# A change to a kernel

A Trainium2 kernel in raw Bass. Each change is traced through the code before it is run; then its result is given, and at the end why.

## The inputs

From the reference program:

~~~python
kernel_name = 'mk_vit_tower_d1_tok_img1024_r4_2ecd1b'
~~~

The reference program's inputs, by name, type and shape:

~~~text
x: float32 [32, 96, 96, 3]
L0_tok_W_proj: float32 [256, 768]
L0_tok_b_proj: float32 [256]
L0_tok_pos_emb: float32 [36, 256]
L0_attn_Wq: float32 [256, 256]
L0_attn_Wk: float32 [256, 256]
L0_attn_Wv: float32 [256, 256]
L0_attn_Wo: float32 [256, 256]
L0_ffn_gate_w: float32 [8, 256]
L0_ffn_w1: float32 [8, 256, 704]
L0_ffn_w2: float32 [8, 704, 256]
L0_ffn_w3: float32 [8, 256, 704]
L0_ffn_sw1: float32 [256, 384]
L0_ffn_sw2: float32 [384, 256]
L0_ffn_sw3: float32 [256, 384]
~~~

## The kernel

This version passes the check below. Parts that the changes do not touch are left out, as marked.

~~~python
from contextlib import ExitStack
import concourse.bass as bass
from concourse import mybir
F32 = mybir.dt.float32
F16 = mybir.dt.float16
I32 = mybir.dt.int32
U32 = mybir.dt.uint32
ALU = mybir.AluOpType
ACT = mybir.ActivationFunctionType
AX = mybir.AxisListType
P = 128
IMAGES, SIDE, CH, PATCH = 32, 96, 3, 16
# ... lines 13 to 15 left out
D = 256
DC = D // P
PD = PATCH * PATCH * CH
PDC = PD // P
RUN = PATCH * CH
TILES = TOK // P
# ... lines 22 to 24 left out
GT = GIMG * SEQ
GROUPS = -(-IMAGES // GIMG)
GPAD = GROUPS * GT
E, HID, SHID = 8, 704, 384
# ... lines 29 to 36 left out
SW = 2 * DC * SHID + SHC * D
STAGE = 3 * D
LAST_CHUNKS = 6
WS, XS, HS = 256.0, 256.0, 16.0
PS, AS = 64.0, 64.0
# ... lines 42 to 44 left out
def vit_moe(nc, x, w_proj, b_proj, pos_emb, wq, wk, wv, wo, gate_w, w1, w2, w3, sw1, sw2, sw3, out):
    ctx = ExitStack()
    with ctx:
# ... lines 48 to 55 left out
        stage = sb("stage", [P, 2, STAGE])
# ... lines 57 to 59 left out
        wproj_nat = early[:, o:o + DC * PD].rearrange("p (c d) -> p c d", c=DC)
        qk = early[:, o:o + 2 * 6 * GT].bitcast(F16).rearrange("p (a h m q) -> p a h m q", a=2, h=2, m=6)
        o += DC * PD
        w_nat = early[:, o:o + 4 * DC * D].rearrange("p (m c d) -> p m c d", m=4, c=DC)
# ... lines 64 to 69 left out
        shared_w = sb("shared_w", [P, 2, SW], F16)
# ... lines 71 to 73 left out
        hres = sb("hres", [P, TILES, D])
# ... lines 75 to 79 left out
        wprojT = fw[:, 0:PDC * D].bitcast(F16).rearrange("p (h q) -> p h q", h=2)
        wT = fw[:, PDC * D:].bitcast(F16).rearrange("p (h m q) -> p h m q", h=2, m=4)
# ... lines 82 to 91 left out
        xh1 = early[:, free:free + 3 * D].rearrange("p (s d) -> p s d", s=3)
        bias_b = early[:, free + 3 * D:free + 4 * D]
        ident = sb("ident", [P, P])
# ... lines 95 to 97 left out
        gnat = xh2[0:E, 0, 0:D]
        gateT = sb("gateT", [P, DC, E])
# ... lines 100 to 136 left out
        bank = [ctx.enter_context(nc.psum_tensor(f"bank{i}", [P, 512], F32)) for i in range(8)]
        OP = (0, 1, 5, 6)
        S = {}
        def s(name):
            if name not in S:
# ... lines 142 to 148 stand in the diff
                  "stage_z tok_i bh_tr bh_hi bh_lo by_mm by_ev acc_init acc_add out_s pb_add").split():
            s(n)
        xv = x.rearrange("b (hp ph) w c -> (b hp) ph (w c)", ph=PATCH).rearrange("(j g) ph q -> g j ph q", g=3)
# ... lines 152 to 154 left out
        def load_patches(eng, G, W):
            for w in range(2):
                c = (2 * W + w) * RUN
                eng.dma_start(px[64 * w:64 * w + 64, W, :].rearrange("p (a r) -> p a r", a=PATCH),
                              xv[G, :, :, c:c + RUN]).then_inc(s(f"px_in{W}"), 16)
# ... lines 160 to 178 left out
        def load_chunk(eng, e, c, n, pieces):
            if not isinstance(n, int) or n >= 2:
                eng.wait_ge(s("w_lo"), n - 1)
            for parts, k, lo, hi, src in pieces:
                eng.dma_start(stage[0:parts, c % 2, lo:hi].rearrange("p (k n) -> p k n", k=k),
                              src).then_inc(s(f"stage_in{c % 2}"), 16)
        def load_expert_chunk(eng, e, c):
            n = e * 6 + c + (4 if isinstance(e, int) and e >= 6 else 0)
            load_chunk(eng, e, c, n, expert_chunk(e, c)[2])
# ... lines 188 to 230 stand in the diff
                    load_expert_chunk(sp, e, c)
            for c in range(6):
                load_expert_chunk(sp, 5, c)
            for c in range(4):
                load_chunk(sp, 6, c, 36 + c, shared_chunk(c)[2])
            for e in range(6, 8):
                for c in range(6):
                    load_expert_chunk(sp, e, c)
            sp.wait_ge(s("scat"), 16 * 2 * TILES)
            sp.dma_start(meta[:, :, :], slots_x.rearrange("(b p) d -> p b d", p=P)[:, :, D:ROW]).then_inc(s("meta_in"), 16)
            def load(b, a):
                sp.dma_start(xblk[:, a, :], slots_x[bass.ds(b * P, P), 0:D]).then_inc(s(f"x_in{a}"), 16)
            load(0, 0)
            load(1, 1)
            with sp.Fori(0, (BLOCKS - 3) // 2) as i:
                for a in (0, 1):
                    sp.wait_ge(s("bx_tr"), 2 * i + a + 1)
                    load(2 * i + a + 2, a)
            sp.wait_ge(s("bx_tr"), BLOCKS - 2)
            load(BLOCKS - 1, 0)
            sp.wait_ge(s("acc_add"), 16 * BLOCKS)
            sp.dma_start(outv, acc[0:TOK, :]).then_inc(s("out_s"), 16)
            sp.wait_ge(s("out_s"), 16)
        @block.gpsimd
        def _(pool):
            n = [0]
            def step(ins):
# ... lines 258 to 264 stand in the diff
            nc.gpsimd.memset(eps[:, :], LN_EPS)
# ... lines 266 to 273 stand in the diff
                step(nc.gpsimd.memset(even[32 * r:32 * r + HD, :], QSCALE))
                step(nc.gpsimd.memset(odd[32 * r:32 * r + HD, :], 0.0))
            step(nc.gpsimd.affine_select(out=amask[0:GT, :], in_=amask[0:GT, :], compare_op=ALU.is_ge, fill=0.0,
                                         base=0, pattern=[[1, GT]], channel_multiplier=-1))
            nc.gpsimd.affine_select(out=amask[0:GT, :].rearrange("p (i q) -> p i q", i=GIMG),
                                    in_=amask[0:GT, :].rearrange("p (i q) -> p i q", i=GIMG),
# ... lines 280 to 290 stand in the diff
            for e in range(E):
                nc.gpsimd.memset(rank[:, e:e + 1], float(E - e))
            for t in range(TILES):
# ... lines 294 to 296 left out
            nc.gpsimd.iota(tokid[:, :], pattern=[[2, TILES]], base=0, channel_multiplier=18).then_inc(s("tok_i"), 1)
            pool.wait_ge(s("pos_in"), 16 * 4)
            pool.wait_ge(s("bias_in"), 16)
# ... lines 300 to 315 stand in the diff
                for k in range(2):
                    pool.indirect_dma_start(slots_x, bass.IndirectOffsetOnAxis(slot[:, k, T:T + 1], 0),
                                            xh2[:, T, :], None).then_inc(s("scat"), 16)
            pool.wait_ge(s("acc_init"), 32 * TILES)
            pool.wait_ge(s("meta_in"), 16)
            for b in range(BLOCKS):
                if b:
                    pool.wait_ge(s("acc_add"), 16 * b)
                pool.wait_ge(s("by_ev"), b + 1)
                pool.indirect_dma_start(acc, bass.IndirectOffsetOnAxis(meta[:, b, E:E + 1].bitcast(I32), 0),
# ... lines 326 to 342 stand in the diff
                nc.scalar.activation(pxT[:, T % 2, 0, 0:512], bank[b][:, :], ACT.Copy, scale=PS).then_inc(s("px_hi"), 1)
                nc.scalar.activation(pxT[:, T % 2, 0, 512:PD], bank[b + 1][:, 0:D], ACT.Copy, scale=PS).then_inc(s("px_hi"), 1)
# ... lines 345 to 371 stand in the diff
                act.wait_ge(s("v_mm"), g + 1)
                nc.scalar.activation(vaug[0:GT, a, :, 0:HD], bank[1][0:GT, 0:D].rearrange("p (h d) -> p h d", h=HEADS),
                                     ACT.Copy, scale=1 / (XS * WS)).then_inc(s("v_ev"), 1)
            def qk_hi(g, a):
                act.wait_ge(s("qk_mm"), g + 1)
                b = bank[0][:, 0:4 * GT].rearrange("p (m q) -> p m q", m=4)
                nc.scalar.activation(qk[:, a, 0, 0:2, :], b[:, 0:2, :], ACT.Copy, scale=even[:, :])
                nc.scalar.activation(qk[:, a, 0, 2:4, :], b[:, 0:2, :], ACT.Copy, scale=odd[:, :])
                nc.scalar.activation(qk[:, a, 0, 4:6, :], b[:, 2:4, :], ACT.Copy,
                                     scale=AS / (XS * WS)).then_inc(s("qk_hi"), 1)
            def squares(g, a):
                for r in range(4):
                    act.wait_ge(s("s_mm"), 4 * g + r + 1)
                    nc.scalar.activation(probs[0:GT, a, 4 * r:4 * r + 4, :],
                                         bank[2 + r][0:GT, 0:4 * GT].rearrange("p (h q) -> p h q", h=4),
                                         ACT.Square, bias=one[0:GT, :], scale=1 / (AS * AS)).then_inc(s("sq"), 1)
            def oT_hi(g, nj):
                act.wait_ge(s("oT_mm"), g + 1)
                for c in range(DC):
                    ins = nc.scalar.activation(oT[:, 0, c, :, bass.ds(6 * g, nj)], turned_o(c, nj), ACT.Copy, scale=AS)
                ins.then_inc(s("oT_hi"), 1)
            def o_evict(g):
# ... lines 394 to 396 left out
                nc.scalar.copy(oraw, bank[6][:, 0:4 * GT].rearrange("p (i q) -> p i q", i=4)).then_inc(s("o_raw"), 1)
            def attend(g, a, e, chunks):
                start = g if isinstance(g, int) else 2
                if start >= 1:
                    o_evict(g - 1)
                if start >= 2:
                    oT_hi(g - 2, 6)
                squares(g, a)
                for c in chunks[:1]:
                    expert_hi(act, e, c)
                if start < GROUPS - 1:
                    qk_hi(g + 1, 1 - a)
                    v_ev(g + 1, 1 - a)
                for c in chunks[1:]:
                    expert_hi(act, e, c)
# ... lines 412 to 418 stand in the diff
                attend(2 * i + 1, 1, i + 1, range(0, 3))
                attend(2 * i + 2, 0, i + 1, range(3, 6))
            attend(9, 1, 5, range(0, 3))
            attend(10, 0, 5, range(3, 4))
# ... lines 423 to 425 left out
            for c in range(4, 6):
                expert_hi(act, 5, c)
            def x2_ev(T):
# ... lines 429 to 432 left out
                nc.scalar.copy(x2f[:, T % 2].rearrange("p c q -> p (c q)"), b).then_inc(s("x2_f"), 1)
                nc.scalar.activation(x2T[:, T, 0].rearrange("p c q -> p (c q)"), b, ACT.Copy,
                                     scale=XS).then_inc(s("x2_hi"), 1)
# ... lines 436 to 445 left out
            def g_act(T):
# ... lines 447 to 449 left out
                nc.scalar.activation(gate[:, 0:SHID], bank[2 * (T % 2)][:, 0:SHID], ACT.Silu,
                                     scale=1 / (XS * WS)).then_inc(s("g_act"), 1)
            def g_hi(T):
                act.wait_ge(s("g_tr"), T + 1)
                nc.scalar.activation(hidT[:, 0, 0:SHC, :].rearrange("p c q -> p (c q)"), bank[6][:, 0:SHID],
                                     ACT.Copy, scale=HS).then_inc(s("g_hi"), 1)
            def acc_init(T):
                act.wait_ge(s("y_add"), T + 1)
                for w in range(2):
                    act.dma_start(accv[T, w], hres[64 * w:64 * w + 64, T, :]).then_inc(s("acc_init"), 16)
            g_act(0)
            for T in range(TILES):
# ... lines 462 to 464 left out
                if T >= 3:
                    for c in (2 * T - 6, 2 * T - 5):
                        expert_hi(act, 6 + c // 6, c % 6)
# ... lines 468 to 471 left out
            def bx_hi(b):
                act.wait_ge(s("bx_tr"), b + 1)
                nc.scalar.activation(xT[:, 0].rearrange("p c q -> p (c q)"), bank[7][:, 0:D], ACT.Copy,
                                     scale=XS).then_inc(s("bx_hi"), 1)
            def silu(b):
                for i in range(2):
                    act.wait_ge(s(f"bg{i}"), b + 1)
                    nc.scalar.activation(gate[:, i * HALF:(i + 1) * HALF], bank[2 * i][:, 0:HALF], ACT.Silu,
                                         scale=1 / (XS * WS)).then_inc(s(f"ba{i}"), 1)
            def h_hi(b):
                act.wait_ge(s("bh_tr"), b + 1)
                nc.scalar.activation(hidT[:, 0, 0:4, :].rearrange("p c q -> p (c q)"), bank[4][:, :], ACT.Copy,
                                     scale=HS).then_inc(s("bh_hi"), 1)
                nc.scalar.activation(hidT[:, 0, 4, :], bank[5][:, 0:P], ACT.Copy, scale=HS)
                nc.scalar.activation(hidT[0:HLAST, 0, 5, :], bank[5][0:HLAST, P:2 * P], ACT.Copy,
                                     scale=HS).then_inc(s("bh_hi"), 1)
            bx_hi(0)
            with act.Fori(0, BLOCKS - 1) as b:
                silu(b)
                bx_hi(b + 1)
                h_hi(b)
            silu(BLOCKS - 1)
            h_hi(BLOCKS - 1)
# ... lines 495 to 504 stand in the diff
                    dve.wait_ge(s("px_hi"), 2 * T + i + 1)
                    ins = v.scalar_tensor_tensor(pxT[:, T % 2, 1, c0:c1], bank[b + i][:, 0:c1 - c0], PS,
                                                 pxT[:, T % 2, 0, c0:c1], ALU.mult, ALU.subtract)
                ins.then_inc(s("px_lo"), 1)
            def ln_stats(T, sfx, res, mm, psum, scale):
                h = hres[:, T, :]
                dve.wait_ge(s(mm), T + 1)
                v.scalar_tensor_tensor(h, psum, scale, h, ALU.mult, ALU.add).then_inc(s(res), 1)
                dve.wait_ge(s(res), T + 1)
                v.bn_stats(stats[:, T, :], h).then_inc(s("st" + sfx), 1)
                dve.wait_ge(s("st" + sfx), T + 1)
                v.bn_aggr(mv[:, T, :], stats[:, T, :]).then_inc(s("ag" + sfx), 1)
            def ln_apply(T, sfx, xh, dst):
                dve.wait_ge(s("sd" + sfx), T + 1)
                v.reciprocal(rstd[:, T:T + 1], std[:, T:T + 1]).then_inc(s("rs" + sfx), 1)
                dve.wait_ge(s("rs" + sfx), T + 1)
                v.tensor_scalar(dst, hres[:, T, :], mv[:, T, 0:1], rstd[:, T:T + 1], ALU.subtract,
                                ALU.mult).then_inc(s(xh), 1)
# ... lines 523 to 529 stand in the diff
            px_lo(1)
            def patch_stats(T):
                if T % 3 == 0:
                    dve.wait_ge(s("pb_add"), T // 3 + 1)
                ln_stats(T, "", "h_res", "h_mm", bank[4 + T % 2][:, 0:D], 1 / (PS * WS))
            patch_stats(0)
            for T in range(TILES + 1):
                if T < TILES:
                    ln_apply(T, "", "xh", xh1[:, T % 3, :])
                if T + 2 < TILES:
# ... lines 540 to 547 stand in the diff
                dve.wait_ge(s("qk_hi"), g + 1)
                b = bank[0][:, 0:4 * GT].rearrange("p (m q) -> p m q", m=4)
                for m, scale in enumerate((even[:, :], odd[:, :], AS / (XS * WS))):
                    ins = v.scalar_tensor_tensor(qk[:, a, 1, 2 * m:2 * m + 2, :], b[:, 2 * (m // 2):2 * (m // 2) + 2, :],
                                                 scale, qk[:, a, 0, 2 * m:2 * m + 2, :], ALU.mult, ALU.subtract)
                ins.then_inc(s("qk_lo"), 1)
            def oT_lo(g, nj):
                dve.wait_ge(s("oT_hi"), g + 1)
                for c in range(DC):
                    at = [oT[:, h, c, :, bass.ds(6 * g, nj)] for h in range(2)]
                    ins = v.scalar_tensor_tensor(at[1], turned_o(c, nj), AS, at[0], ALU.mult, ALU.subtract)
                ins.then_inc(s("oT_lo"), 1)
            def masked(g, a):
                for r in range(4):
                    dve.wait_ge(s("sq"), 4 * g + r + 1)
                    pr = probs[0:GT, a, 4 * r:4 * r + 4, :]
                    v.scalar_tensor_tensor(pr, pr, 1.0, amask[0:GT, :].unsqueeze(1).to_broadcast([GT, 4, GT]),
                                           ALU.add, ALU.mult).then_inc(s("a_rdy"), 1)
            def o_norm(g, a):
                dve.wait_ge(s("o_turn"), g + 1)
                ov = bank[7][0:GT, :].rearrange("p (h d) -> p h d", h=HEADS)
                v.tensor_scalar(zz[0:GT, a, :], ov[:, :, HD], 2 * ATT_EPS, None, ALU.add).then_inc(s("o_z"), 1)
                dve.wait_ge(s("o_z"), g + 1)
                v.reciprocal(rz[0:GT, a, :], zz[0:GT, a, :]).then_inc(s("o_r"), 1)
# ... lines 572 to 600 stand in the diff
            dve.wait_ge(s("zero_done"), 64)
            dve.wait_ge(s("tok_i"), 1)
            v.tensor_scalar(tokid[64:P, :], tokid[64:P, :], 18 * 64 - 1, None, ALU.subtract).then_inc(s("tok_i"), 1)
            dve.wait_ge(s("tok_i"), 2)
            v.tensor_copy(xh2[:, :, ROW - 1].bitcast(I32), tokid[:, :])
            def x2_lo(T):
                dve.wait_ge(s("x2_hi"), T + 1)
                v.scalar_tensor_tensor(x2T[:, T, 1].rearrange("p c q -> p (c q)"), bank[2 + T % 2][:, 0:D], XS,
                                       x2T[:, T, 0].rearrange("p c q -> p (c q)"), ALU.mult,
                                       ALU.subtract).then_inc(s("x2_lo"), 1)
            def attended_stats(T):
                ln_stats(T, "2", "op_res", "op_mm", bank[OP[T % 4]][:, 0:D], 1 / (AS * WS))
            attended_stats(0)
            for T in range(TILES + 1):
                if T < TILES:
# ... lines 616 to 625 stand in the diff
            def step(ins):
                n[0] += 1
                ins.then_inc(s("rt"), 1)
                dve.wait_ge(s("rt"), n[0])
            def bc(col):
                return col.unsqueeze(2).to_broadcast([P, TILES, E])
            incl, ends = tsum[0], csum[1]
            def choose_experts():
# ... lines 634 to 636 left out
                step(v.tensor_tensor(ldiff, lg, bc(lmax), ALU.subtract))
# ... lines 638 to 640 left out
                step(v.tensor_tensor(score, ex, bc(rsum), ALU.mult))
                step(v.tensor_reduce(w_1, score, AX.X, ALU.max))
                step(v.tensor_tensor(eq1, score, bc(w_1), ALU.is_equal))
                step(v.tensor_tensor(cand1, eq1, rank[:, :].unsqueeze(1).to_broadcast([P, TILES, E]), ALU.mult))
                step(v.tensor_reduce(best1, cand1, AX.X, ALU.max))
                step(v.tensor_tensor(sel1, cand1, bc(best1), ALU.is_equal))
                step(v.scalar_tensor_tensor(score2, sel1, -2.0, score, ALU.mult, ALU.add))
                step(v.tensor_reduce(w_2, score2, AX.X, ALU.max))
                step(v.tensor_tensor(eq2, score2, bc(w_2), ALU.is_equal))
                step(v.tensor_tensor(cand2, eq2, rank[:, :].unsqueeze(1).to_broadcast([P, TILES, E]), ALU.mult))
# ... lines 651 to 653 left out
            def slot_weights():
                v.tensor_tensor(xh2[:, :, D:D + E], score, sel1, ALU.mult).then_inc(s("rt"), 1)
                n[0] += 1
                dve.wait_ge(s("rt"), n[0])
                step(v.tensor_tensor(ps1, score, sel2, ALU.mult))
                step(v.tensor_tensor(xh2[:, :, D:D + E], xh2[:, :, D:D + E], ps1, ALU.add))
            def count_tokens():
# ... lines 661 to 669 left out
                step(v.tensor_tensor(cmp_n, incl[:, 7 + TILES, :].unsqueeze(2).to_broadcast([P, E, TILES]),
                                     thr[:, :].unsqueeze(1).to_broadcast([P, E, TILES]), ALU.is_gt))
# ... lines 672 to 675 left out
            def place_tokens():
                step(v.tensor_tensor(pos, bank[5][:, 0:TILES * E].rearrange("p (t e) -> p t e", e=E),
                                     incl[:, 7:7 + TILES, :], ALU.add))
                step(v.scalar_tensor_tensor(pos, ends[:, 7:7 + E].unsqueeze(1).to_broadcast([P, TILES, E]),
                                            float(P), pos, ALU.mult, ALU.add))
                v.tensor_tensor(ps1, pos, sel1, ALU.mult)
                step(v.tensor_tensor(ps2, pos, sel2, ALU.mult))
# ... lines 683 to 686 left out
            def blocks_experts():
                step(v.tensor_tensor(cmp_b, ends[:, 8:].unsqueeze(1).to_broadcast([P, BLOCKS, E]),
                                     bidx[:, :].unsqueeze(2).to_broadcast([P, BLOCKS, E]), ALU.is_le))
                step(v.tensor_reduce(blkf, cmp_b, AX.X, ALU.add))
                v.tensor_scalar(blk[:, :], blkf, float(E - 1), None, ALU.min).then_inc(s("blk_s"), 1)
                step(v.tensor_scalar(rblk, blkf, float(E - 1), -1.0, ALU.min, ALU.mult))
                step(v.tensor_scalar(rblk, rblk, float(E), None, ALU.add))
                step(v.tensor_tensor(onehot, rank[:, :].unsqueeze(1).to_broadcast([P, BLOCKS, E]),
                                     rblk.unsqueeze(2).to_broadcast([P, BLOCKS, E]), ALU.is_equal))
            def g_mul(T):
# ... lines 697 to 699 left out
                v.scalar_tensor_tensor(hid[:, 0:SHID], bank[2 * (T % 2) + 1][:, 0:SHID], 1 / (XS * WS), gate[:, 0:SHID],
                                       ALU.mult, ALU.mult).then_inc(s("g_mul"), 1)
            def g_lo(T):
                dve.wait_ge(s("g_hi"), T + 1)
                v.scalar_tensor_tensor(hidT[:, 1, 0:SHC, :].rearrange("p c q -> p (c q)"), bank[6][:, 0:SHID], HS,
                                       hidT[:, 0, 0:SHC, :].rearrange("p c q -> p (c q)"), ALU.mult,
                                       ALU.subtract).then_inc(s("g_lo"), 1)
            def y_add(T):
                dve.wait_ge(s("y_mm"), T + 1)
# ... lines 709 to 714 stand in the diff
                if T + 1 < TILES:
                    g_mul(T + 1)
                if T >= 3:
                    for c in (2 * T - 6, 2 * T - 5):
                        expert_lo(dve, 6 + c // 6, c % 6)
# ... lines 720 to 731 left out
            step(v.tensor_tensor(erow, meta[:, :, 0:E], onehot, ALU.mult))
            step(v.tensor_reduce(wts[:, :], erow, AX.X, ALU.add))
            def mul(b):
                for i in range(2):
                    dve.wait_ge(s(f"ba{i}"), b + 1)
                    ins = v.scalar_tensor_tensor(hid[:, i * HALF:(i + 1) * HALF], bank[2 * i + 1][:, 0:HALF],
                                                 1 / (XS * WS), gate[:, i * HALF:(i + 1) * HALF], ALU.mult, ALU.mult)
                ins.then_inc(s("bm"), 1)
            def bx_lo(b):
                dve.wait_ge(s("bx_hi"), b + 1)
                v.scalar_tensor_tensor(xT[:, 1].rearrange("p c q -> p (c q)"), bank[7][:, 0:D], XS,
                                       xT[:, 0].rearrange("p c q -> p (c q)"), ALU.mult,
                                       ALU.subtract).then_inc(s("bx_lo"), 1)
            def y_ev(b, a, added):
# ... lines 746 to 748 left out
                v.tensor_scalar(ysb[:, a, :], bank[6][:, 0:D], wts[:, bass.ds(b, 1)], 1 / (HS * WS),
                                ALU.mult, ALU.mult).then_inc(s("by_ev"), 1)
            def h_lo(b):
                dve.wait_ge(s("bh_hi"), 2 * b + 1)
                v.scalar_tensor_tensor(hidT[:, 1, 0:4, :].rearrange("p c q -> p (c q)"), bank[4][:, :], HS,
                                       hidT[:, 0, 0:4, :].rearrange("p c q -> p (c q)"), ALU.mult, ALU.subtract)
                dve.wait_ge(s("bh_hi"), 2 * b + 2)
                v.scalar_tensor_tensor(hidT[:, 1, 4, :], bank[5][:, 0:P], HS, hidT[:, 0, 4, :], ALU.mult, ALU.subtract)
                v.scalar_tensor_tensor(hidT[0:HLAST, 1, 5, :], bank[5][0:HLAST, P:2 * P], HS, hidT[0:HLAST, 0, 5, :],
                                       ALU.mult, ALU.subtract).then_inc(s("bh_lo"), 1)
# ... lines 759 to 765 left out
            with dve.Fori(0, (BLOCKS - 5) // 2) as i:
# ... lines 767 to 777 left out
                h_lo(b)
            y_ev(BLOCKS - 1, 0, 16 * (BLOCKS - 2))
# ... lines 780 to 822 stand in the diff
                                 wprojT[:, 0, k * D:(k + 1) * D], wprojT[:, 1, k * D:(k + 1) * D], k == 0, k == PDC - 1)
# ... lines 824 to 846 stand in the diff
                for m in range(2):
                    for c in range(DC):
                        for k in range(DC):
                            at = k * D + c * P
                            ins = passes(bank[0][:, (2 * m + c) * GT:(2 * m + c + 1) * GT],
                                         lambda h: wT[:, h, m, at:at + P], x[0][k], x[1][k], k == 0, k == DC - 1)
# ... lines 853 to 855 left out
                for k in range(DC):
                    ins = passes(bank[1][0:GT, 0:D], lambda h: x[h][k], wT[:, 0, 2, k * D:(k + 1) * D],
                                 wT[:, 1, 2, k * D:(k + 1) * D], k == 0, k == DC - 1)
                ins.then_inc(s("v_mm"), 1)
            def scores(g, a):
                pe.wait_ge(s("qk_lo"), g + 1)
                for r in range(4):
# ... lines 863 to 866 left out
                    ins.then_inc(s("s_mm"), 1)
# ... lines 868 to 879 left out
            def by_query(g, before):
# ... lines 881 to 883 left out
                for i in range(4):
                    ins = t.transpose(bank[7][0:GT, i * P:(i + 1) * P], oraw[:, i, :], ident[:, :])
# ... lines 886 to 892 left out
            def attend(g, a):
                start = g if isinstance(g, int) else 2
                scores(g, a)
                if start >= 1:
                    by_query(g - 1, start >= 2)
                if start < GROUPS - 1:
                    project(g + 1, 1 - a)
                values(g, a)
                if start >= 1:
                    turn_o(g - 1, 1 - a)
# ... lines 903 to 914 left out
            def oproj(T):
                if T >= 4:
                    pe.wait_ge(s("op_res"), T - 3)
                for k in range(DC):
                    ins = passes(bank[OP[T % 4]][:, 0:D], lambda h: oT[:, h, k, 2 * T:2 * T + 2, :].rearrange("p w j -> p (w j)"),
                                 wT[:, 0, 3, k * D:(k + 1) * D], wT[:, 1, 3, k * D:(k + 1) * D], k == 0, k == DC - 1)
                ins.then_inc(s("op_mm"), 1)
            def x2t(T):
                pe.wait_ge(s("xh2_s"), T + 1)
                for k in range(DC):
                    ins = t.transpose(bank[2 + T % 2][:, k * P:(k + 1) * P], xh2[:, T, k * P:(k + 1) * P], ident[:, :])
                ins.then_inc(s("x2_tr"), 1)
            def logits(T):
                pe.wait_ge(s("x2_f"), T + 1)
                for k in range(DC):
                    ins = t.matmul(bank[4][:, T * E:(T + 1) * E], x2f[:, T % 2, k, :], gateT[:, k, :],
# ... lines 931 to 943 left out
            def s_up(T):
                if T >= 2:
                    pe.wait_ge(s("g_mul"), T - 1)
                for i in range(2):
                    for k in range(DC):
                        o = (i * DC + k) * SHID
                        ins = passes(bank[2 * (T % 2) + i][:, 0:SHID], lambda h: x2T[:, T, h, k, :],
                                     shared_w[:, 0, o:o + SHID], shared_w[:, 1, o:o + SHID], k == 0, k == DC - 1)
                ins.then_inc(s("g_mm"), 1)
# ... lines 953 to 958 stand in the diff
            t.matmul(bank[5][:, P:P + TILES * E], ones[:, :], selr, start=True, stop=True).then_inc(s("pre_mm"), 1)
            def s_turn(T):
# ... lines 961 to 963 left out
                for k in range(SHC):
                    ins = t.transpose(bank[6][:, k * P:(k + 1) * P], hid[:, k * P:(k + 1) * P], ident[:, :])
                ins.then_inc(s("g_tr"), 1)
            def s_down(T):
# ... lines 968 to 970 left out
                for k in range(SHC):
                    o = 2 * DC * SHID + k * D
                    ins = passes(bank[7][:, 0:D], lambda h: hidT[:, h, k, :], shared_w[:, 0, o:o + D],
                                 shared_w[:, 1, o:o + D], k == 0, k == SHC - 1)
# ... lines 975 to 984 left out
            pe.wait_ge(s("w_lo"), 52)
            def bx(b, a, count):
                pe.wait_ge(s(f"x_in{a}"), count)
                for k in range(DC):
                    ins = t.transpose(bank[7][:, k * P:(k + 1) * P], xblk[:, a, k * P:(k + 1) * P], ident[:, :])
# ... lines 990 to 1053 left out
~~~

## The check

Each version is built for the chip and then run in the instruction-level simulator with its race detector on. The run must end, and the outputs must be finite and agree with the reference within bounds. A version can fail by a data race, a semaphore race, a deadlock, NaN or inf, wrong values, a read of memory that it has not written, or a refusal by the build. The simulator fills memory that was never written with NaN and refuses most reads of bytes that still belong to an earlier tile. The race detector takes semaphore waits and drains, with what follows from them, as order. Queue order serves between TensorE's matmuls and transposes, except in the row-tile case below; on another engine it does not order a compute instruction's write after an earlier compute instruction's read, whatever the distance. It also counts as data races, when nothing orders them, two engines on one PSUM bank and 32-partition quadrant, reads included; two matmuls from different row tiles of one tiling mode into one bank and quadrant; and two Pool instructions in which different Q7 cores both read or both write the same 16 partitions, the cores being counted from each operand's start partition. A wait on an engine's compute instruction covers its earlier compute instructions. Most reads of SBUF or PSUM bytes last written under another tensor's name are refused, padding included.

## Change 1, to the kernel above

~~~diff
--- before.py
+++ after.py
@@ -142,7 +142,7 @@
                 S[name] = sem(name)
             return S[name]
         for n in ("wproj_in w_in gate_in bias_in pos_in px_in0 px_in1 px_in2 stage_in0 stage_in1 w_hi w_lo zero_done "
-                  "pool_step consts w_tr fw_hi fw_lo gateT_s px_tr px_hi px_lo h_mm h_res st ag sd rs xh x_tr x_hi x_lo "
+                  "pool_step ident_s consts w_tr fw_hi fw_lo gateT_s px_tr px_hi px_lo h_mm h_res st ag sd rs xh x_tr x_hi x_lo "
                   "qk_mm qk_hi qk_lo v_mm v_ev s_mm sq a_rdy o_mm o_raw o_turn o_z o_r o_n oT_mm oT_hi oT_lo pad_z "
                   "op_mm op_res st2 ag2 sd2 rs2 xh2_s x2_tr x2_f x2_hi x2_lo lg_mm rt ex_s pre_mm sel_s slot_s blk_s "
                   "g_mm g_act g_mul g_tr g_hi g_lo y_mm y_add scat x_in0 x_in1 bx_tr bx_hi bx_lo bg0 bg1 ba0 ba1 bm meta_in "
@@ -188,43 +188,38 @@
         def split_hi(act, dst, size, c, count):
             act.wait_ge(s(f"stage_in{c % 2}"), count)
             nc.scalar.activation(dst, stage[:, c % 2, 0:size], ACT.Copy, scale=WS).then_inc(s("w_hi"), 1)
-        def split_lo(dve, dst, hi, size, c, n):
-            dve.wait_ge(s("w_hi"), n + 1)
-            nc.vector.scalar_tensor_tensor(dst, stage[:, c % 2, 0:size], WS, hi, ALU.mult, ALU.subtract).then_inc(s("w_lo"), 1)
+        def split_lo(eng, dst, hi, size, c, n):
+            eng.wait_ge(s("w_hi"), n + 1)
+            eng.scalar_tensor_tensor(dst, stage[:, c % 2, 0:size], WS, hi, ALU.mult, ALU.subtract).then_inc(s("w_lo"), 1)
         def expert_at(e, half, off, size):
             return experts[:, bass.ds(e * (2 * WEXP) + (half * WEXP + off), size)]
         def expert_hi(act, e, c):
             off, size, _ = expert_chunk(e, c)
             split_hi(act, expert_at(e, 0, off, size), size, c, arrived(e, c))
-        def expert_lo(dve, e, c):
+        def expert_lo(eng, e, c):
             off, size, _ = expert_chunk(e, c)
             n = e * 6 + c + (4 if isinstance(e, int) and e >= 6 else 0)
-            split_lo(dve, expert_at(e, 1, off, size), expert_at(e, 0, off, size), size, c, n)
+            split_lo(eng, expert_at(e, 1, off, size), expert_at(e, 0, off, size), size, c, n)
         def shared_hi(act, c):
             off, size, _ = shared_chunk(c)
             split_hi(act, shared_w[:, 0, off:off + size], size, c,
                      (6 * 48 if c % 2 == 0 else 6 * 64) + 16 * (c // 2) + 16)
-        def shared_lo(dve, c):
+        def shared_lo(eng, c):
             off, size, _ = shared_chunk(c)
-            split_lo(dve, shared_w[:, 1, off:off + size], shared_w[:, 0, off:off + size], size, c, 36 + c)
+            split_lo(eng, shared_w[:, 1, off:off + size], shared_w[:, 0, off:off + size], size, c, 36 + c)
         def x1_at(half, c, T):
             return x1T[:, half, c, 0:TOK].rearrange("p (j t w) -> p t w j", t=TILES, w=2)[:, T]
         def turned_o(c, nj):
             return bank[7][:, c * GT:(c + 1) * GT].rearrange("p (j q) -> p q j", j=6)[:, :, 0:nj]
         @block.sync
         def _(sp):
-            load_patches(sp, 0, 0)
-            sp.dma_start(wproj_nat, w_proj.rearrange("(c p) d -> p c d", p=P)).then_inc(s("wproj_in"), 16)
-            for W in range(1, 3):
+            for W in range(3):
                 load_patches(sp, 0, W)
+            for T in range(3, TILES):
+                sp.wait_ge(s("px_tr"), T - 2)
+                load_patches(sp, T // 3, T % 3)
             sp.wait_ge(s("stage_z"), 1)
-            for G in range(1, 3):
-                for W in range(3):
-                    sp.wait_ge(s("px_tr"), 3 * (G - 1) + W + 1)
-                    load_patches(sp, G, W)
-                for c in range(2):
-                    load_expert_chunk(sp, 0, 2 * (G - 1) + c)
-            for c in range(4, 6):
+            for c in range(6):
                 load_expert_chunk(sp, 0, c)
             with sp.Fori(1, 5) as e:
                 for c in range(6):
@@ -258,7 +253,14 @@
                 n[0] += 1
                 ins.then_inc(s("pool_step"), 1)
                 pool.wait_ge(s("pool_step"), n[0])
-            nc.gpsimd.memset(ident[:, :], 0.0)
+            step(nc.gpsimd.memset(ident[:, :], 0.0))
+            nc.gpsimd.affine_select(out=ident[:, :], in_=ident[:, :], compare_op=ALU.not_equal, fill=1.0,
+                                    base=0, pattern=[[-1, P]], channel_multiplier=1).then_inc(s("ident_s"), 1)
+            for w in range(2):
+                for b in range(2):
+                    pool.dma_start(hres[64 * w + b:64 * w + 64:2, :, :],
+                                   pos_emb[18 * b + w:18 * b + 18:2, :].unsqueeze(0).to_broadcast([32, TILES, D])
+                                   ).then_inc(s("pos_in"), 16)
             nc.gpsimd.memset(tri[:, :], 1.0)
             nc.gpsimd.memset(ones[:, :], 1.0)
             nc.gpsimd.memset(one[:, :], 1.0)
@@ -266,8 +268,6 @@
             nc.gpsimd.memset(even[:, :], 0.0)
             nc.gpsimd.memset(odd[:, :], QSCALE)
             step(nc.gpsimd.memset(amask[:, :], 1.0))
-            step(nc.gpsimd.affine_select(out=ident[:, :], in_=ident[:, :], compare_op=ALU.not_equal, fill=1.0,
-                                         base=0, pattern=[[-1, P]], channel_multiplier=1))
             step(nc.gpsimd.affine_select(out=tri[:, :], in_=tri[:, :], compare_op=ALU.is_gt, fill=0.0,
                                          base=0, pattern=[[1, P]], channel_multiplier=-1))
             for r in range(4):
@@ -280,11 +280,6 @@
                                     compare_op=ALU.is_ge, fill=0.0, base=0,
                                     pattern=[[-SEQ, GIMG], [0, SEQ]], channel_multiplier=1).then_inc(s("consts"), 1)
             nc.gpsimd.memset(stage[:, :, :], 0.0).then_inc(s("stage_z"), 1)
-            for w in range(2):
-                for b in range(2):
-                    pool.dma_start(hres[64 * w + b:64 * w + 64:2, :, :],
-                                   pos_emb[18 * b + w:18 * b + 18:2, :].unsqueeze(0).to_broadcast([32, TILES, D])
-                                   ).then_inc(s("pos_in"), 16)
             nc.gpsimd.memset(x1T[:, :, :, TOK:GPAD], 0.0).then_inc(s("pad_z"), 1)
             step(nc.gpsimd.memset(vaug[:, :, :, HD:VW], 0.0))
             nc.gpsimd.memset(vaug[:, :, :, HD:HD + 1], 1.0).then_inc(s("pad_z"), 1)
@@ -300,16 +295,24 @@
             for T in range(0, TILES, 3):
                 nc.gpsimd.tensor_tensor(hres[:, T:T + 3, :], hres[:, T:T + 3, :],
                                         bias_b.unsqueeze(1).to_broadcast([P, 3, D]), ALU.add).then_inc(s("pb_add"), 1)
-            pool.wait_ge(s("w_tr"), 4)
+            pool.wait_ge(s("w_tr"), 6)
             step(nc.gpsimd.memset(xh2[:, :, :], 0.0))
             step(nc.gpsimd.iota(xh2[:, :, ROW - 1:ROW].bitcast(I32), pattern=[[0, TILES], [0, 1]], base=TOK,
                                 channel_multiplier=1))
-            pool.wait_ge(s("px_tr"), TILES)
+            for c in range(6):
+                expert_lo(pool, 0, c)
             sv = slots_x.rearrange("(n p) d -> p n d", p=P)
             for a in range(0, BLOCKS, TILES):
                 k = min(TILES, BLOCKS - a)
                 pool.dma_start(sv[:, a:a + k, :], xh2[:, 0:k, :]).then_inc(s("zero_done"), 16)
             pool.dma_start(acc[TOK:TOK + P, :], xh2[:, 0, 0:D]).then_inc(s("zero_done"), 16)
+            with pool.Fori(1, 5) as e:
+                for c in range(6):
+                    expert_lo(pool, e, c)
+            for c in range(6):
+                expert_lo(pool, 5, c)
+            for c in range(4):
+                shared_lo(pool, c)
             pool.wait_ge(s("slot_s"), 1)
             pool.wait_ge(s("zero_done"), 64)
             for T in range(TILES):
@@ -326,17 +329,18 @@
                                         ysb[:, b % 2, :], None, compute_op=ALU.add).then_inc(s("acc_add"), 16)
         @block.scalar
         def _(act):
+            act.dma_start(wproj_nat, w_proj.rearrange("(c p) d -> p c d", p=P)).then_inc(s("wproj_in"), 16)
+            act.dma_start(bias_b, b_proj.unsqueeze(0).to_broadcast([P, D])).then_inc(s("bias_in"), 16)
             for m, w in enumerate((wq, wk, wv, wo)):
                 act.dma_start(w_nat[:, m], w.rearrange("(c p) d -> p c d", p=P)).then_inc(s("w_in"), 16)
             act.dma_start(gnat, gate_w).then_inc(s("gate_in"), 16)
-            act.dma_start(bias_b, b_proj.unsqueeze(0).to_broadcast([P, D])).then_inc(s("bias_in"), 16)
             act.wait_ge(s("w_tr"), 1)
             for i in range(3):
-                nc.scalar.activation(wprojT[:, 0, i * 512:(i + 1) * 512], bank[i][:, :], ACT.Copy,
+                nc.scalar.activation(wprojT[:, 0, i * 512:(i + 1) * 512], bank[4 + i][:, :], ACT.Copy,
                                      scale=WS).then_inc(s("fw_hi"), 1)
             def w_hi(m):
-                act.wait_ge(s("w_tr"), m + 2 if m < 2 else 4)
-                nc.scalar.activation(wT[:, 0, m], bank[3 + m][:, :], ACT.Copy, scale=WS).then_inc(s("fw_hi"), 1)
+                act.wait_ge(s("w_tr"), m + 2)
+                nc.scalar.activation(wT[:, 0, m], bank[7][:, :], ACT.Copy, scale=WS).then_inc(s("fw_hi"), 1)
             def px_hi(T):
                 act.wait_ge(s("px_tr"), T + 1)
                 b = 2 * (T % 2)
@@ -345,27 +349,28 @@
             def x_hi(T):
                 act.wait_ge(s("x_tr"), T + 1)
                 for c in range(DC):
-                    ins = nc.scalar.activation(x1_at(0, c, T), bank[6 + T % 2][:, c * P:(c + 1) * P].rearrange("p (w j) -> p w j", w=2),
+                    ins = nc.scalar.activation(x1_at(0, c, T), bank[6][:, c * P:(c + 1) * P].rearrange("p (w j) -> p w j", w=2),
                                                ACT.Copy, scale=XS)
                 ins.then_inc(s("x_hi"), 1)
             def std_dev(T, sfx):
                 act.wait_ge(s("ag" + sfx), T + 1)
                 nc.scalar.activation(std[:, T:T + 1], mv[:, T, 1:2], ACT.Sqrt, bias=eps[:, :]).then_inc(s("sd" + sfx), 1)
-            act.wait_ge(s("consts"), 1)
-            for m in range(4):
-                w_hi(m)
-            nc.scalar.copy(gateT[:, :, :].rearrange("p c e -> p (c e)"),
-                           bank[7][:, 0:DC * E]).then_inc(s("gateT_s"), 1)
             px_hi(0)
             px_hi(1)
+            act.wait_ge(s("consts"), 1)
             std_dev(0, "")
             for T in range(TILES + 1):
                 if T + 2 < TILES:
                     px_hi(T + 2)
                 if T:
                     x_hi(T - 1)
-                if T in (4, 5, 6, 7, 8, 9):
-                    expert_hi(act, 0, T - 4)
+                if T < 4:
+                    w_hi(T)
+                elif T == 4:
+                    act.wait_ge(s("w_tr"), 6)
+                    nc.scalar.copy(gateT[:, :, :].rearrange("p c e -> p (c e)"), bank[7][:, 0:DC * E]).then_inc(s("gateT_s"), 1)
+                if T >= 6:
+                    expert_hi(act, 0, T - 6)
                 if T + 1 < TILES:
                     std_dev(T + 1, "")
             def v_ev(g, a):
@@ -412,7 +417,7 @@
             act.wait_ge(s("pad_z"), 2)
             qk_hi(0, 0)
             v_ev(0, 0)
-            attend(0, 0, 0, ())
+            attend(0, 0, 0, range(4, 6))
             attend(1, 1, 1, range(0, 3))
             attend(2, 0, 1, range(3, 6))
             with act.Fori(1, 4) as i:
@@ -495,10 +500,14 @@
         @block.vector
         def _(dve):
             v = nc.vector
-            for i in range(7):
+            for i in range(3):
                 dve.wait_ge(s("fw_hi"), i + 1)
-                hi, lo = ((wprojT[:, h, i * 512:(i + 1) * 512] if i < 3 else wT[:, h, i - 3]) for h in range(2))
-                v.scalar_tensor_tensor(lo, bank[i][:, :], WS, hi, ALU.mult, ALU.subtract).then_inc(s("fw_lo"), 1)
+                v.scalar_tensor_tensor(wprojT[:, 1, i * 512:(i + 1) * 512], bank[4 + i][:, :], WS,
+                                       wprojT[:, 0, i * 512:(i + 1) * 512], ALU.mult, ALU.subtract).then_inc(s("fw_lo"), 1)
+            def w_lo(m):
+                dve.wait_ge(s("fw_hi"), m + 4)
+                v.scalar_tensor_tensor(wT[:, 1, m], bank[7][:, :], WS, wT[:, 0, m], ALU.mult,
+                                       ALU.subtract).then_inc(s("fw_lo"), 1)
             def px_lo(T):
                 b = 2 * (T % 2)
                 for i, (c0, c1) in enumerate(((0, 512), (512, PD))):
@@ -523,7 +532,7 @@
             def x_lo(T):
                 dve.wait_ge(s("x_hi"), T + 1)
                 for c in range(DC):
-                    ins = v.scalar_tensor_tensor(x1_at(1, c, T), bank[6 + T % 2][:, c * P:(c + 1) * P].rearrange("p (w j) -> p w j", w=2),
+                    ins = v.scalar_tensor_tensor(x1_at(1, c, T), bank[6][:, c * P:(c + 1) * P].rearrange("p (w j) -> p w j", w=2),
                                                  XS, x1_at(0, c, T), ALU.mult, ALU.subtract)
                 ins.then_inc(s("x_lo"), 1)
             px_lo(0)
@@ -540,8 +549,8 @@
                     px_lo(T + 2)
                 if T:
                     x_lo(T - 1)
-                if T >= 4:
-                    expert_lo(dve, 0, T - 4)
+                if T < 4:
+                    w_lo(T)
                 if T + 1 < TILES:
                     patch_stats(T + 1)
             def qk_lo(g, a):
@@ -572,29 +581,25 @@
                 dve.wait_ge(s("o_r"), g + 1)
                 v.tensor_tensor(onorm[0:GT, a, :].rearrange("p (h d) -> p h d", h=HEADS), ov[:, :, 0:HD],
                                 rz[0:GT, a, :].unsqueeze(2).to_broadcast([GT, HEADS, HD]), ALU.mult).then_inc(s("o_n"), 1)
-            def attend(g, a, e, chunks):
+            def attend(g, a):
                 start = g if isinstance(g, int) else 2
                 if start >= 2:
                     oT_lo(g - 2, 6)
                 masked(g, a)
                 if start >= 1:
                     o_norm(g - 1, 1 - a)
-                for c in chunks[:1]:
-                    expert_lo(dve, e, c)
                 if start < GROUPS - 1:
                     qk_lo(g + 1, 1 - a)
-                for c in chunks[1:]:
-                    expert_lo(dve, e, c)
             dve.wait_ge(s("consts"), 1)
             qk_lo(0, 0)
-            attend(0, 0, 0, ())
-            attend(1, 1, 1, range(0, 3))
-            attend(2, 0, 1, range(3, 6))
+            attend(0, 0)
+            attend(1, 1)
+            attend(2, 0)
             with dve.Fori(1, 4) as i:
-                attend(2 * i + 1, 1, i + 1, range(0, 3))
-                attend(2 * i + 2, 0, i + 1, range(3, 6))
-            attend(9, 1, 5, range(0, 3))
-            attend(10, 0, 5, range(3, 4))
+                attend(2 * i + 1, 1)
+                attend(2 * i + 2, 0)
+            attend(9, 1)
+            attend(10, 0)
             oT_lo(GROUPS - 2, 6)
             o_norm(GROUPS - 1, 0)
             oT_lo(GROUPS - 1, 64 - 6 * (GROUPS - 1))
@@ -616,10 +621,6 @@
                     ln_apply(T, "2", "xh2_s", xh2[:, T, 0:D])
                 if T:
                     x2_lo(T - 1)
-                if T < 2:
-                    expert_lo(dve, 5, 4 + T)
-                elif T % 2 == 0 and T < 10:
-                    shared_lo(dve, T // 2 - 1)
                 if T + 1 < TILES:
                     attended_stats(T + 1)
             n = [0]
@@ -709,6 +710,8 @@
                 v.scalar_tensor_tensor(hres[:, T, :], bank[7][:, 0:D], 1 / (HS * WS), hres[:, T, :],
                                        ALU.mult, ALU.add).then_inc(s("y_add"), 1)
             def shared_tile(T):
+                if T == 3:
+                    dve.wait_ge(s("w_lo"), 40)
                 if T:
                     y_add(T - 1)
                 g_lo(T)
@@ -780,43 +783,44 @@
         @block.tensor
         def _(pe):
             t = nc.tensor
-            pe.wait_ge(s("consts"), 1)
-            pe.wait_ge(s("wproj_in"), 16)
-            for c in range(DC):
-                for k in range(PDC):
-                    ins = t.transpose(bank[k // 2][:, (k % 2) * D + c * P:(k % 2) * D + (c + 1) * P],
-                                      wproj_nat[:, c, k * P:(k + 1) * P], ident[:, :])
-            ins.then_inc(s("w_tr"), 1)
-            for m in range(4):
-                if m < 2:
-                    pe.wait_ge(s("w_in"), 64)
-                for c in range(DC):
-                    for k in range(DC):
-                        ins = t.transpose(bank[3 + m][:, k * D + c * P:k * D + (c + 1) * P],
-                                          w_nat[:, m, c, k * P:(k + 1) * P], ident[:, :])
-                if m < 2:
-                    ins.then_inc(s("w_tr"), 1)
-            pe.wait_ge(s("gate_in"), 16)
-            for k in range(DC):
-                ins = t.transpose(bank[7][:, k * E:(k + 1) * E], gnat[:, k * P:(k + 1) * P], ident[0:E, 0:E])
-            ins.then_inc(s("w_tr"), 1)
             def passes(psum, stat, hi, lo, first, last):
                 t.matmul(psum, stat(0), lo, start=first, stop=False)
                 t.matmul(psum, stat(0), hi, start=False, stop=False)
                 return t.matmul(psum, stat(1), hi, start=False, stop=last)
             def tr(T):
                 pe.wait_ge(s(f"px_in{T % 3}"), 32 * (T // 3) + 32)
-                if T < 2:
-                    pe.wait_ge(s("fw_lo"), 2 * T + 2 if T == 0 else 4)
                 for k in range(PDC):
                     ins = t.transpose(bank[2 * (T % 2) + k // 4][:, (k % 4) * P:(k % 4 + 1) * P],
                                       px[:, T % 3, k * P:(k + 1) * P], ident[:, :])
                 ins.then_inc(s("px_tr"), 1)
+            def turn_wproj():
+                pe.wait_ge(s("wproj_in"), 16)
+                for c in range(DC):
+                    for k in range(PDC):
+                        ins = t.transpose(bank[4 + k // 2][:, (k % 2) * D + c * P:(k % 2) * D + (c + 1) * P],
+                                          wproj_nat[:, c, k * P:(k + 1) * P], ident[:, :])
+                ins.then_inc(s("w_tr"), 1)
+            def turn_w(m):
+                if m == 0:
+                    pe.wait_ge(s("w_in"), 64)
+                else:
+                    pe.wait_ge(s("fw_lo"), 3 + m)
+                for c in range(DC):
+                    for k in range(DC):
+                        ins = t.transpose(bank[7][:, k * D + c * P:k * D + (c + 1) * P],
+                                          w_nat[:, m, c, k * P:(k + 1) * P], ident[:, :])
+                ins.then_inc(s("w_tr"), 1)
+            def turn_gate():
+                pe.wait_ge(s("gate_in"), 16)
+                pe.wait_ge(s("fw_lo"), 7)
+                for k in range(DC):
+                    ins = t.transpose(bank[7][:, k * E:(k + 1) * E], gnat[:, k * P:(k + 1) * P], ident[0:E, 0:E])
+                ins.then_inc(s("w_tr"), 1)
             def mm(T):
                 pe.wait_ge(s("px_lo"), T + 1)
-                if T < 2:
-                    pe.wait_ge(s("fw_lo"), 7)
-                else:
+                if T == 0:
+                    pe.wait_ge(s("fw_lo"), 3)
+                elif T >= 2:
                     pe.wait_ge(s("h_res"), T - 1)
                 for k in range(PDC):
                     ins = passes(bank[4 + T % 2][:, 0:D], lambda h: pxT[:, T % 2, h, k * P:(k + 1) * P],
@@ -824,23 +828,28 @@
                 ins.then_inc(s("h_mm"), 1)
             def xt(T):
                 pe.wait_ge(s("xh"), T + 1)
-                if T < 2:
-                    pe.wait_ge(s("gateT_s"), 1)
-                else:
-                    pe.wait_ge(s("x_lo"), T - 1)
+                if T:
+                    pe.wait_ge(s("x_lo"), T)
                 for k in range(DC):
-                    ins = t.transpose(bank[6 + T % 2][:, k * P:(k + 1) * P], xh1[:, T % 3, k * P:(k + 1) * P], ident[:, :])
+                    ins = t.transpose(bank[6][:, k * P:(k + 1) * P], xh1[:, T % 3, k * P:(k + 1) * P], ident[:, :])
                 ins.then_inc(s("x_tr"), 1)
+            pe.wait_ge(s("ident_s"), 1)
             tr(0)
+            turn_wproj()
             tr(1)
             for T in range(TILES):
                 mm(T)
                 if T + 2 < TILES:
                     tr(T + 2)
+                if T < 4:
+                    turn_w(T)
+                elif T == 4:
+                    turn_gate()
                 if T:
                     xt(T - 1)
             xt(TILES - 1)
             pe.wait_ge(s("x_lo"), TILES)
+            pe.wait_ge(s("gateT_s"), 1)
             pe.wait_ge(s("pad_z"), 2)
             def project(g, a, first=False):
                 x = [[x1T[:, h, k, bass.ds(g * GT, GT)] for k in range(DC)] for h in range(2)]
@@ -953,6 +962,7 @@
             pe.wait_ge(s("w_lo"), 40)
             pe.wait_ge(s("x2_lo"), TILES)
             s_up(0)
+            pe.wait_ge(s("consts"), 1)
             pe.wait_ge(s("sel_s"), 1)
             selr = sel.rearrange("p t e -> p (t e)")
             t.matmul(bank[5][:, 0:TILES * E], tri[:, :], selr, start=True, stop=True)
~~~

### Trace

1. Hunks in order.
- Semaphore list: `ident_s` added.
- `split_lo`, `expert_lo`, `shared_lo`: the engine becomes an argument (`stage`, `experts`, `shared_w`, `w_lo`).
- Sync: all patch loads go first, then `stage_z`, then the six chunks of expert 0.
- Pool: `ident` is built first and counted on `ident_s`; the `pos_in` DMAs move up; `w_tr` 4 becomes 6; the `px_tr` wait goes; 40 low halves are added.
- ACT: takes the `wproj_nat` DMA; weights come from banks 4-6 and 7; `w_hi`, the gate copy and the `expert_hi` calls move.
- x turns: bank 6 only. `attend(0)` on ACT gets chunks 4 and 5.
- DVE: `w_lo(m)` per tile; 40 low halves removed; a `w_lo` 40 wait added at `T == 3`.
- PE: weight transposes are interleaved with tiles; waits on `ident_s`, `fw_lo`, `gateT_s` and a late `consts` wait.

2. Tile count. 32 images of 36 tokens give TOK = 1152, so TILES = 9. Sync loads T = 3..8 wait `px_tr` 1..6, each being the transpose that last read slot T % 3. `tr(T)` waits `32 * (T // 3) + 32`, matching two DMAs per slot visit. The cumulative counts are sound.

3. `ident`. Is it complete before the transposes? `step(memset)` waits on Pool, the `affine_select` increments `ident_s`, and PE waits for 1 before `tr(0)`. Later reads on PE are covered. Its other Pool constants are `tri` and `ones`; the new `consts` wait stands before `tri` is read. ACT waits `consts` before `eps`, while `px_hi` uses only immediate scales. DVE keeps its `consts` wait before `odd`, `even` and `amask`. Nothing is read early.

4. Banks 4-6. `turn_wproj` writes them once; ACT reads, then DVE waits `fw_hi` i+1 and reads. `mm(0)` waits `fw_lo` 3, so all three banks are free and `wprojT` is complete; `mm(1)` on bank 5 and `xt(0)` on bank 6 follow on PE. `tr(0)` and `tr(1)` use banks 0-3, untouched by weights. `tr(2)` follows `mm(0)`, whose `px_lo` 1 wait says bank 0/1 was read by DVE, which itself waited for `px_hi`. No two engines meet there.

5. Bank 7. `turn_w(0)` is its first use. `turn_w(1)` waits `fw_lo` 4 = `w_lo(0)`, and `w_lo(0)` waits `fw_hi` 4 = `w_hi(0)`. `turn_w(3)` waits 6, the gate waits 7. ACT counts `w_tr` 2..5 for m = 0..3 and 6 for the gate: 1 + 4 + 1 increments. The attention phase begins only after PE waits `gateT_s`. Closed.

6. Bank 6. `xt(T)` waits `x_lo` T, so `x_lo(T-1)` has ended; that followed `x_hi(T-1)`. `xt(0)` has no such wait but comes after the `fw_lo` 3 of step 4. Single buffering is safe; `pe.wait_ge(s("x_lo"), TILES)` closes the last trip.

7. Can the three streams block each other?
- T = 0: PE runs `mm(0)`, `tr(2)`, `turn_w(0)`; ACT `px_hi(2)`, `w_hi(0)`, `std_dev(1)`; DVE `ln_apply(0)`, `px_lo(2)`, `w_lo(0)`, `patch_stats(1)`.
- T = 1: `mm(1)` needs only `px_lo` 2, so `h_mm` 2 frees DVE. `turn_w(1)` needs `w_lo(0)`, which lies ahead of `patch_stats(1)`. `xt(0)` then frees `x_hi(0)`.
- T = 2: `turn_w(2)` needs `fw_lo` 5 = `w_lo(1)`. DVE reaches it after `x_lo(0)`, which needs `x_hi(0)` from `xt(0)`, already issued. `xt(1)` needs `x_lo` 1, also reached.
- T = 4: the gate needs `w_lo(3)` in DVE's T = 3, after `x_lo(2)`, fed by `xt(2)` in PE's T = 3. Closed without a cycle.
- T = 8: `mm(8)` needs `h_res` 7; `xt(7)` and the final `xt(8)` need `x_lo` 7 and 8, both from earlier trips.

8. Does Pool join a cycle? Its `w_tr` 6 wait follows `pb_add`, which needs only input DMAs. `px_hi`, `mm` and the turns up to T = 4 need nothing later from Pool. ACT does `expert_hi(0, 0..3)` at T = 6..9; chunk 2's load waits `w_lo` 1, supplied by Pool after `w_tr` 6. Chunks 4 and 5 come in ACT's `attend(0)`, where `squares`, `qk_hi(1)` and `v_ev(1)` depend on PE and DVE only. Then the four zero DMAs (`zero_done` 64) precede experts 1-5 on Pool, and DVE needs `zero_done` only after attention. `slot_s` is waited after `shared_lo(3)`; the unprinted ACT lines hold the `shared_hi` calls.

9. Order of chunks. ACT yields e = 1 in attends 1 and 2, e = 2..4 in its loop with i = 1..3, e = 5 in attends 9 and 10 and after. Pool's `Fori(1, 5)` covers 1..4 and then 5, shared 0..3: n = 0..39. `load_chunk` waits n-1, meaning low half n-2 finished; that low half waited `w_hi` n-1, so both readers of the slot are done.

10. `w_lo` with two incrementing engines: can increments mix? Pool gives 1..40. DVE's first is `expert_lo(dve, 6, 0)` in `shared_tile(3)`, after `dve.wait_ge(s("w_lo"), 40)`. Waits up to 40 are met by Pool alone, and 52 needs 40 + 12. PE's 40 for shared weights therefore still covers every Pool write. No semaphore race.

11. Is `scalar_tensor_tensor` legal on Pool? All operands (`stage`, `experts`, `shared_w`) are SBUF; the Trainium skill's PSUM page bars Pool only from PSUM. The skill does not list this instruction for Pool, a residual risk. Every operand starts at partition 0, so a core keeps the same 16 partitions. The stage memset precedes the loads through `stage_z`.

12. `xh2`. `gnat` lives there; `w_tr` 6 means the gate transposes read it. The memset and iota are stepped before the DMAs. DVE waits `zero_done` 64 before writing it. Dropping `px_tr` removes nothing this data needs, because the memset already preceded that wait.

13. Views now used earlier: `pxT` and `x1T` are written while `w_nat` is still read. Their declarations are left out. Pool already cleared the `x1T` pad with no weight wait, which hints at separate space; `pxT` stays unverified. `qk` lies over `wproj_nat`, read long before `qk_hi`. `bias_b` is loaded early in both versions, and `xh1` sits directly below it from `free`.

14. Forecast: no fault follows from the printed lines. The riskiest new access is Pool's low halves beside DVE's on one counter, closed by `dve.wait_ge(s("w_lo"), 40)`. Left over are the Pool instruction's legality and the hidden `pxT` overlay. A pass is expected.

Verdict before the run: it passes the check (chance of passing: 77 in 100).

### Result

The version was refused by the build.

~~~text
ValueError: I-322: Engine Pool is invalid for TensorScalarPtr instruction. Must be DVE. A scalar_tensor_tensor runs only on the Vector engine (DVE), and the compiler refuses the program. Use nc.vector.scalar_tensor_tensor
  line 249, in vit_moe: @block.gpsimd
  line 303, in _: expert_lo(pool, 0, c)
  line 202, in expert_lo: split_lo(eng, expert_at(e, 1, off, size), expert_at(e, 0, off, size), size, c, n)
  line 193, in split_lo: eng.scalar_tensor_tensor(dst, stage[:, c % 2, 0:size], WS, hi, ALU.mult, ALU.subtract).then_inc(s("w_lo"), 1)
~~~

## Trying a fix

The build refuses `expert_lo(pool, 0, c)`: the call reaches `eng.scalar_tensor_tensor` in `split_lo`, and that instruction runs only on DVE. The change set this off by passing `pool` where `nc.vector` stood. The loop over experts 1 to 4, expert 5 and `shared_lo(pool, c)` repeat the slip, 40 low halves in all. To keep them on Pool, a repair needs instructions Pool accepts, with a wait between dependent ones. `tensor_tensor` already runs there for `hres`. Multiplying `stage` by a 256 column, subtracting `hi` in place and copying to `dst` gives the same value. Subtracting in place also matters for partitions a partial load may leave stale: repeated scaling by 256 alone could overflow them. Chunks with n of 40 and above belong to DVE and keep the fused form.

~~~diff
--- before.py
+++ after.py
@@ -93,4 +93,5 @@
         bias_b = early[:, free + 3 * D:free + 4 * D]
         ident = sb("ident", [P, P])
+        ws_col = sb("ws_col", [P, 1])
         tri = sb("tri", [P, P])
         ones = sb("ones", [P, P])
@@ -143,5 +144,5 @@
             return S[name]
         for n in ("wproj_in w_in gate_in bias_in pos_in px_in0 px_in1 px_in2 stage_in0 stage_in1 w_hi w_lo zero_done "
-                  "pool_step ident_s consts w_tr fw_hi fw_lo gateT_s px_tr px_hi px_lo h_mm h_res st ag sd rs xh x_tr x_hi x_lo "
+                  "pool_step ident_s w_sc w_df consts w_tr fw_hi fw_lo gateT_s px_tr px_hi px_lo h_mm h_res st ag sd rs xh x_tr x_hi x_lo "
                   "qk_mm qk_hi qk_lo v_mm v_ev s_mm sq a_rdy o_mm o_raw o_turn o_z o_r o_n oT_mm oT_hi oT_lo pad_z "
                   "op_mm op_res st2 ag2 sd2 rs2 xh2_s x2_tr x2_f x2_hi x2_lo lg_mm rt ex_s pre_mm sel_s slot_s blk_s "
@@ -191,5 +192,13 @@
         def split_lo(eng, dst, hi, size, c, n):
             eng.wait_ge(s("w_hi"), n + 1)
-            eng.scalar_tensor_tensor(dst, stage[:, c % 2, 0:size], WS, hi, ALU.mult, ALU.subtract).then_inc(s("w_lo"), 1)
+            st = stage[:, c % 2, 0:size]
+            if isinstance(n, int) and n >= 40:
+                nc.vector.scalar_tensor_tensor(dst, st, WS, hi, ALU.mult, ALU.subtract).then_inc(s("w_lo"), 1)
+                return
+            nc.gpsimd.tensor_tensor(st, st, ws_col[:, :].to_broadcast([P, size]), ALU.mult).then_inc(s("w_sc"), 1)
+            eng.wait_ge(s("w_sc"), n + 1)
+            nc.gpsimd.tensor_tensor(st, st, hi, ALU.subtract).then_inc(s("w_df"), 1)
+            eng.wait_ge(s("w_df"), n + 1)
+            nc.gpsimd.tensor_copy(dst, st).then_inc(s("w_lo"), 1)
         def expert_at(e, half, off, size):
             return experts[:, bass.ds(e * (2 * WEXP) + (half * WEXP + off), size)]
@@ -266,4 +275,5 @@
             nc.gpsimd.memset(one[:, :], 1.0)
             nc.gpsimd.memset(eps[:, :], LN_EPS)
+            nc.gpsimd.memset(ws_col[:, :], WS)
             nc.gpsimd.memset(even[:, :], 0.0)
             nc.gpsimd.memset(odd[:, :], QSCALE)
~~~

Pool now issues only `tensor_tensor` and `tensor_copy`. `w_hi` n+1 puts the in-place write after ACT's read, `w_sc` and `w_df` order the chain, and the slot's next load waits for `w_lo` of the final copy. Scaling by 256 is exact and the remainder is rounded once. New risks are one small SBUF tensor, two semaphores, a mixed-dtype subtraction on Pool and the hidden overlays around `pxT`. A pass remains likelier than not. Chance of passing: 76 in 100.

The patched version passed the check.

The run confirms that the build accepts the Pool chain and that its waits and values pass; the patched version was not run on a chip. The patch cures the fault. It gives up the single fused instruction for three with two waits. "Pool now issues only" holds for the low halves; the block also issues `memset`, `iota` and DMAs. Stale partitions are a guess at left-out loads, and no run tested the in-place subtraction alone.

## Why change 1 failed

The deciding rule comes from the message: `scalar_tensor_tensor` belongs to the Vector engine wherever its operands lie. The Trainium skill's PSUM page bars Pool only from PSUM operands, and all operands here are in SBUF, so that page does not decide the case. Before the change the formula was protected by the literal `nc.vector` in `split_lo`, with every printed caller in the vector block.

On a chip. The build refuses this version, so no program exists and nothing reaches a chip.

The trace in hindsight. Step 11 went wrong. It asked the right question, "Is `scalar_tensor_tensor` legal on Pool?", then answered it with SBUF placement and start partitions and demoted the rest to "a residual risk". Legal memory was taken as a legal instruction. Step 14 carried the slip on: it ranked the shared `w_lo` counter as the riskiest access, left the instruction's legality as a remainder and forecast a pass.

The printed code offered a hint. In the kernel before the change, the printed Pool block computes with `memset`, `affine_select`, `iota` and `tensor_tensor`, while every printed `scalar_tensor_tensor` was on the Vector engine. The diff's replacement of `nc.vector` by `eng` was the only place where that op changed engine. The hint does not prove the rule; it marks the op as the first thing to settle.

The counts in steps 2, 5, 9 and 10 agree with the code. Step 13 left the `pxT` overlay unverified; it was never a finding, and the patched version, which leaves the early `px_hi` calls as the change placed them, passed the check.

To carry over. When a change moves compute to another engine, check the instruction itself for that engine as well as its operands' memory. In this case `scalar_tensor_tensor` had to stay on the Vector engine even with all operands in SBUF; the same arithmetic could move only as instructions that Pool accepts.
